# A change to a kernel

A Trainium2 kernel in Tile for eight cores. Each change is traced through the code before it is run; then its result is given, and at the end why.

## The inputs

From the reference program:

~~~python
kernel_name = 'mk_adaln_d1_jaxref_r4_bd4b18'
~~~

The reference program's inputs, by name, type and shape, before any split over the cores:

~~~text
L0_attn_x: bfloat16 [8, 1024, 256]
L0_attn_A: bfloat16 [256, 256]
L0_attn_B: bfloat16 [256, 256]
L0_attn_C: bfloat16 [256, 256]
L0_attn_gamma: bfloat16 [256]
L0_attn_beta: bfloat16 [256]
L0_ffn_wf: bfloat16 [256, 256]
L0_ffn_uf: bfloat16 [256, 256]
L0_ffn_bf: bfloat16 [256]
L0_ffn_wi: bfloat16 [256, 256]
L0_ffn_ui: bfloat16 [256, 256]
L0_ffn_bi: bfloat16 [256]
L0_ffn_wc: bfloat16 [256, 256]
L0_ffn_uc: bfloat16 [256, 256]
L0_ffn_bc: bfloat16 [256]
L0_ffn_wo: bfloat16 [256, 256]
L0_ffn_uo: bfloat16 [256, 256]
L0_ffn_bo: bfloat16 [256]
L0_ffn_in_c: bfloat16 [256]
L0_c: bfloat16 [8, 256]
L0_wmod: bfloat16 [256, 1536]
~~~

## The kernel

This version passes the check below. Lines that stand in the diff are not repeated here, as marked.

~~~python
import numpy as np
import concourse.bass as bass
from concourse import mybir
from concourse.libnrt import (
    PhysicalAddress,
    get_dma_mask_from_physical,
    logical_to_physical_core_id,
)
from concourse.masks import make_identity
F32 = mybir.dt.float32
BF16 = mybir.dt.bfloat16
ACT = mybir.ActivationFunctionType
ALU = mybir.AluOpType
P = 128
D = 256
NB = 8
S = 1024
LN_EPS = 1e-05
N_CORES = 8
CH = 8
# ... lines 21 to 30 stand in the diff
    nc = tc.nc
    out = outs[0]
    x = ins["L0_attn_x"]
    groups = [list(range(N_CORES))]
    with (
# ... lines 36 to 67 stand in the diff
            eng.dma_start(out=t[:], in_=ins[name][:, :].rearrange("(h p) i -> p h i", p=P))
            wnat[name] = t
        load_w("L0_attn_B", nc.scalar)
        load_w("L0_attn_A", nc.scalar)
        mask_tab = nc.inline_tensor(
            np.repeat((np.arange(N_CORES) > 0).astype(np.float32)[:, None], P, axis=1), name="halo_mask"
# ... lines 74 to 92 stand in the diff
            for h in range(2):
                for k in range(2):
                    nc.tensor.transpose(p[:, k, h * P : (h + 1) * P], wnat[name][:, h, k * P : (k + 1) * P], ident[:])
            t = const.tile([P, 2, D], BF16, name="T_" + name)
            if eng is nc.scalar:
                nc.scalar.copy(t[:], p[:])
            else:
                eng.tensor_copy(t[:], p[:])
            wT[name] = t
        sg8 = work.tile([NB, D], F32, name="sg8", bufs=1)
        nc.scalar.activation(sg8[:], c8[:], ACT.Sigmoid)
        s8 = work.tile([NB, D], BF16, name="s8", bufs=1)
        nc.vector.tensor_mul(s8[:], sg8[:], c8[:])
        sT = const.tile([P, 2, NB], BF16, name="sT")
        p = ps("D", [P, 2, NB], BF16)
# ... lines 108 to 320 stand in the diff
                me = int(arm) % 128
                root = logical_to_physical_core_id(lg - rank, arm.node_id_4, trn_type="TRN2")
                if rank == 0:
                    cc.wait_entry_barrier(synchronizes=[r[:] for r in recv])
                    total = sum(
# ... lines 326 to 347 stand in the diff
                            dma_engine_mask=get_dma_mask_from_physical(me, root),
                        )
~~~

## The check

Each version is built for the chip and then run in the instruction-level simulator with its race detector on. The run must end, and the outputs must be finite and agree with the reference within bounds. A version can fail by a data race, a semaphore race, a deadlock, NaN or inf, wrong values, a read of memory that it has not written, or a refusal by the build. The simulator fills memory that was never written with NaN and refuses most reads of bytes that still belong to an earlier tile. Tile gives a tile its slot at its first write; tiles of one tag take their slots in the order in which the code first writes them, while other ready work may be reordered; a deadlock over slots is found when the kernel is built.

## Change 1, to the kernel above

~~~diff
--- before.py
+++ after.py
@@ -21,10 +21,10 @@
 NCH = 16
 HALO = 3
 ROUNDS = HALO + 1
-NG = 2
-GB = NB // NG
-PIECES = 4
-PB = NB // PIECES
+HC = HALO * NB
+PIECES = ((0, 4), (4, 2), (6, 2))
+HJ = 4
+HN = HJ * NCH
 def input_shard_spec():
     return {}
 def kernel(tc, ins, outs):
@@ -36,32 +36,25 @@
         tc.tile_pool(name="const", bufs=1) as const,
         tc.tile_pool(name="work", bufs=3) as work,
         tc.tile_pool(name="psum", bufs=2, space=bass.MemoryType.PSUM) as psum,
-        tc.tile_pool(name="dram", bufs=1, space=bass.MemoryType.DRAM) as dram,
     ):
         def ps(tag, shape, dtype=F32):
             return psum.tile(shape, dtype, name="ps_" + tag, tag=tag)
-        pid = nc.partition_id()
-        xh0 = const.tile([P, D], BF16, name="xh0")
-        xh1 = const.tile([64, D], BF16, name="xh1")
-        xg = [const.tile([P, GB, D], BF16, name=f"xg{g}") for g in range(NG)]
+        pid = nc.sync.partition_id()
         start = pid * P
         hstart = (pid * P + (S - HALO * CH)) % S
         c8 = const.tile([NB, D], BF16, name="c8")
         nc.scalar.dma_start(out=c8[:], in_=ins["L0_c"][:, :])
-        for g in range(NG):
-            nc.sync.dma_start(
-                out=xg[g][:],
-                in_=x[g * GB : (g + 1) * GB, bass.ds(start, P), :].rearrange("b s d -> s b d"),
-            )
-            if g == 0:
-                for b in range(NB):
-                    pass
+        wmod = const.tile([P, 2, 6 * D], BF16, name="wmod")
+        wmod_src = ins["L0_wmod"][:, :].rearrange("(k p) n -> p k n", p=P)
+        nc.scalar.dma_start(out=wmod[:, :, 0 : 2 * D], in_=wmod_src[:, :, 0 : 2 * D])
+        xh0 = const.tile([P, D], BF16, name="xh0")
+        xh1 = const.tile([64, D], BF16, name="xh1")
+        xt = const.tile([P, CH, D], BF16, name="xt")
+        x_src = x[:, bass.ds(start, P), :].rearrange("b (s j) d -> s b j d", j=CH)
         nc.sync.dma_start(out=xh0[:], in_=x[:, bass.ds(hstart, 16), :])
+        nc.sync.dma_start(out=xt[:, 0:2, :], in_=x_src[:, :, 0:2, :])
         nc.sync.dma_start(out=xh1[:], in_=x[:, bass.ds(hstart + 16, 8), :])
-        ident = const.tile([P, P], BF16, name="ident")
-        make_identity(nc, ident[:])
-        wmod = const.tile([P, 2, 6 * D], BF16, name="wmod")
-        nc.scalar.dma_start(out=wmod[:], in_=ins["L0_wmod"][:, :].rearrange("(k p) n -> p k n", p=P))
+        nc.sync.dma_start(out=xt[:, 2:CH, :], in_=x_src[:, :, 2:CH, :])
         wnat = {}
         def load_w(name, eng):
             t = const.tile([P, 2, D], BF16, name="nat_" + name)
@@ -74,19 +67,38 @@
         )
         mask = const.tile([P, 1], F32, name="mask")
         nc.sync.dma_start(out=mask[:], in_=mask_tab[bass.ds(pid, 1), :].rearrange("o p -> p o"))
-        gam8 = const.tile([NB, D], BF16, name="gam8")
-        bet8 = const.tile([NB, D], BF16, name="bet8")
-        for t, nm in ((gam8, "L0_attn_gamma"), (bet8, "L0_attn_beta")):
-            nc.gpsimd.dma_start(out=t[:], in_=ins[nm][:].partition_broadcast(NB))
-        rows = const.tile([1, 5, D], BF16, name="rows")
+        nc.sync.dma_start(out=wmod[:, :, 2 * D :], in_=wmod_src[:, :, 2 * D :])
+        gam = const.tile([P, D], BF16, name="gam")
+        bet = const.tile([P, D], BF16, name="bet")
+        nc.sync.dma_start(out=gam[:], in_=ins["L0_attn_gamma"][:].partition_broadcast(P))
+        nc.sync.dma_start(out=bet[:], in_=ins["L0_attn_beta"][:].partition_broadcast(P))
+        rows = const.tile([P, 5, D], BF16, name="rows")
+        nc.gpsimd.memset(rows[:], 0.0)
+        load_w("L0_attn_C", nc.sync)
+        for nm in ("wf", "wi", "wc"):
+            load_w("L0_ffn_" + nm, nc.sync)
         for i, nm in enumerate(("bf", "bi", "bc", "bo", "in_c")):
-            nc.gpsimd.dma_start(out=rows[:, i, :], in_=ins["L0_ffn_" + nm][:].unsqueeze(0))
-        for nm in ("L0_attn_C", "L0_ffn_wf", "L0_ffn_wi", "L0_ffn_wc", "L0_ffn_uf", "L0_ffn_ui", "L0_ffn_uc", "L0_ffn_wo", "L0_ffn_uo"):
-            load_w(nm, nc.gpsimd)
-        ones = const.tile([1, P], BF16, name="ones")
-        nc.vector.memset(ones[:], 1.0)
-        mhalf = const.tile([P, 1], F32, name="mhalf")
+            nc.sync.dma_start(out=rows[0:1, i, :], in_=ins["L0_ffn_" + nm][:].unsqueeze(0))
+        for nm in ("uf", "ui", "uc", "wo", "uo"):
+            load_w("L0_ffn_" + nm, nc.sync)
+        ident = const.tile([P, P], BF16, name="ident")
+        make_identity(nc, ident[:])
+        mhalf = const.tile([P, 4], F32, name="mhalf")
         nc.vector.memset(mhalf[:], -0.5)
+        mvs = const.tile([P, 10, 2], F32, name="mvs")
+        nc.vector.memset(mvs[:], 1.0)
+        sel64 = const.tile([P, NB, HN], BF16, name="sel64")
+        nc.vector.tensor_copy(sel64[:], ident[:, 0:NB].unsqueeze(2).broadcast_to([P, NB, HN]))
+        selo = const.tile([P, NCH, NB], BF16, name="selo")
+        nc.vector.tensor_copy(selo[:], ident[:, 0:NB].unsqueeze(1).broadcast_to([P, NCH, NB]))
+        one0 = const.tile([P, HN], BF16, name="one0")
+        nc.vector.tensor_copy(one0[:], ident[:, 0:1].broadcast_to([P, HN]))
+        cen = const.tile([P, 2, D], BF16, name="cen")
+        nc.gpsimd.memset(cen[:], -1.0 / D)
+        for k in range(2):
+            nc.vector.tensor_add(cen[:, k, k * P : (k + 1) * P], cen[:, k, k * P : (k + 1) * P], ident[:])
+        biasr = const.tile([P, 4, D], BF16, name="biasr")
+        nc.gpsimd.memset(biasr[:], 0.0)
         wT = {}
         def transpose_w(name, eng):
             p = ps("C", [P, 2, D], BF16)
@@ -108,213 +120,258 @@
         for k in range(2):
             nc.tensor.transpose(p[:, k, :], s8[:, k * P : (k + 1) * P], ident[0:NB, 0:NB])
         nc.vector.tensor_copy(sT[:], p[:])
-        modT = const.tile([P, 4, 2, NB], F32, name="modT")
-        p = ps("D", [P, 4, 2, NB])
-        first = True
-        for pi, sl in enumerate((0, 1, 3, 4)):
-            for dk in range(2):
-                for k in range(2):
-                    lo = sl * D + dk * P
-                    nc.tensor.matmul(
-                        p[:, pi, dk, :], lhsT=wmod[:, k, lo : lo + P], rhs=sT[:, k, :],
-                        start=first, stop=(pi == 3 and dk == 1 and k == 1),
-                    )
-                    first = False
-        nc.vector.tensor_copy(modT[:], p[:])
-        for pi in (1, 3):
-            nc.vector.tensor_scalar_add(modT[:, pi], modT[:, pi], 1.0)
-        SA, CA, SB, CB = (modT[:, i] for i in range(4))
+        def mod_cols(sl, tagn):
+            t = const.tile([P, 2, 2, NB], F32, name="mod" + tagn)
+            p = ps("D", [P, 2, 2, NB])
+            for i in range(2):
+                for dk in range(2):
+                    for k in range(2):
+                        lo = (sl + i) * D + dk * P
+                        nc.tensor.matmul(p[:, i, dk, :], lhsT=wmod[:, k, lo : lo + P], rhs=sT[:, k, :],
+                                         start=(i == 0 and dk == 0 and k == 0), stop=(i == 1 and dk == 1 and k == 1))
+            nc.vector.tensor_copy(t[:, 0], p[:, 0])
+            nc.vector.tensor_scalar_add(t[:, 1], p[:, 1], 1.0)
+            return t
+        modA = mod_cols(0, "A")
         modH = const.tile([P, 2, 2, NB], F32, name="modH")
-        nc.vector.tensor_scalar_mul(modH[:], modT[:, 0:2], mask[:])
-        def ln_stats(src, rows_, tagn):
-            st = work.tile([P, 6], F32, name="st" + tagn)
+        nc.vector.tensor_scalar_mul(modH[:], modA[:], mask[:])
+        transpose_w("L0_attn_B", nc.scalar)
+        transpose_w("L0_attn_A", nc.scalar)
+        rst = const.tile([P, 10], F32, name="rst")
+        def pow_rstd(dst, var, n, tagn):
+            ve = work.tile([P, n], F32, name="ve" + tagn)
+            nc.vector.tensor_scalar_add(ve[:], var, LN_EPS)
+            nc.gpsimd.tensor_tensor(dst, ve[:], mhalf[:, 0:n], op=ALU.pow)
+        def bn(src, rows_, dst):
+            st = work.tile([P, 6], F32, name="st")
             nc.vector.bn_stats(st[:rows_], src)
-            mv = work.tile([P, 2], F32, name="mv" + tagn)
-            nc.vector.bn_aggr(mv[:rows_], st[:rows_])
-            rstd = work.tile([P, 1], F32, name="rs" + tagn)
-            ve = work.tile([P, 1], F32, name="ve" + tagn)
-            nc.vector.tensor_scalar_add(ve[:rows_], mv[:rows_, 1:2], LN_EPS)
-            nc.gpsimd.tensor_tensor(rstd[:rows_], ve[:rows_], mhalf[:rows_], op=ALU.pow)
-            return mv, rstd
-        hT = [const.tile([P, 2, CH, GB, HALO + NCH], BF16, name=f"hT{g}") for g in range(NG)]
-        transpose_w("L0_attn_B", nc.vector)
-        transpose_w("L0_attn_A", nc.scalar)
-        def halo(xt, nrow, s0, ns):
-            mv, rstd = ln_stats(xt[:nrow], nrow, "h")
-            xn = work.tile([P, D], BF16, name="xnh")
-            nc.vector.tensor_scalar(xn[:nrow], xt[:nrow], mv[:nrow, 0:1], rstd[:nrow], op0=ALU.subtract, op1=ALU.mult)
+            nc.vector.bn_aggr(dst, st[:rows_])
+        def stats_batch(lo, hi):
+            for i in range(lo, hi):
+                src, n = ((xt[:, 0, :], P), (xh0[:], P), (xh1[:], 64), *((xt[:, j, :], P) for j in range(1, CH)))[i]
+                bn(src, n, mvs[:n, i, :])
+            pow_rstd(rst[:, lo:hi], mvs[:, lo:hi, 1], hi - lo, f"s{lo}")
+        stats_batch(0, 3)
+        hT = const.tile([P, 2, CH, HC + P], BF16, name="hT")
+        def normalise(src, n, i, tagn):
+            xn = work.tile([P, D], BF16, name="xn" + tagn)
+            nc.vector.tensor_scalar(xn[:n], src, mvs[:n, i, 0:1], rst[:n, i : i + 1], op0=ALU.subtract, op1=ALU.mult)
             p = ps("C", [P, 2, P], BF16)
             for k in range(2):
-                nc.tensor.transpose(p[:, k, 0:nrow], xn[:nrow, k * P : (k + 1) * P], ident[:nrow, :nrow])
+                nc.tensor.transpose(p[:, k, 0:n], xn[:n, k * P : (k + 1) * P], ident[:n, :n])
+            return p
+        def tile_h(j):
+            p = normalise(xt[:, j, :], P, 0 if j == 0 else j + 2, "a")
+            tmp = work.tile([P, 2, P], BF16, name="tmpa")
+            nc.vector.tensor_mul(
+                tmp[:].rearrange("p k (s b) -> p k s b", b=NB), p[:].rearrange("p k (s b) -> p k s b", b=NB),
+                modA[:, 1].unsqueeze(2).broadcast_to([P, 2, NCH, NB]))
+            eng = nc.gpsimd if j % 2 else nc.vector
+            eng.tensor_add(
+                hT[:, :, j, HC:].rearrange("p k (s b) -> p k s b", b=NB),
+                tmp[:].rearrange("p k (s b) -> p k s b", b=NB),
+                modA[:, 0].unsqueeze(2).broadcast_to([P, 2, NCH, NB]))
+        def halo(src, n, i, s0, ns):
+            p = normalise(src, n, i, "h")
             w = ns * CH
             tmp = work.tile([P, 2, NB, 16], F32, name="htmp")
             for k in range(2):
                 nc.vector.tensor_mul(
-                    tmp[:, k, :, 0:w],
-                    p[:, k, 0:nrow].rearrange("p (b w) -> p b w", w=w),
-                    modH[:, 1, k, :].unsqueeze(2).broadcast_to([P, NB, w]),
-                )
-                for g in range(NG):
-                    nc.vector.tensor_add(
-                        hT[g][:, k, :, :, s0 : s0 + ns].rearrange("p j b s -> p b s j"),
-                        tmp[:, k, g * GB : (g + 1) * GB, 0:w].rearrange("p b (s j) -> p b s j", j=CH),
-                        modH[:, 0, k, g * GB : (g + 1) * GB].unsqueeze(2).unsqueeze(3).broadcast_to([P, GB, ns, CH]),
-                    )
-        halo(xh0, P, 0, 2)
-        halo(xh1, 64, 2, 1)
-        for b in range(NB):
-            g, bl = divmod(b, GB)
-            xt = xg[g][:, bl, :]
-            mv, rstd = ln_stats(xt, P, "a")
-            xn = work.tile([P, D], BF16, name="xn")
-            nc.vector.tensor_scalar(xn[:], xt, mv[:, 0:1], rstd[:], op0=ALU.subtract, op1=ALU.mult)
-            p = ps("C", [P, 2, P], BF16)
-            for k in range(2):
-                nc.tensor.transpose(p[:, k, :], xn[:, k * P : (k + 1) * P], ident[:])
-            for k in range(2):
-                dst = hT[g][:, k, :, bl, HALO:]
-                src = p[:, k, :].rearrange("p (s j) -> p j s", j=CH)
-                if k == 0:
-                    nc.scalar.activation(dst, src, ACT.Identity, scale=CA[:, k, b : b + 1], bias=SA[:, k, b : b + 1])
-                else:
-                    nc.vector.tensor_scalar(dst, src, CA[:, k, b : b + 1], SA[:, k, b : b + 1], op0=ALU.mult, op1=ALU.add)
-        p = ps("D", [NB, 2, D])
-        for i, sl in enumerate((2, 5)):
-            for k in range(2):
-                nc.tensor.matmul(p[:, i, :], lhsT=sT[:, k, :], rhs=wmod[:, k, sl * D : (sl + 1) * D],
-                                 start=(i == 0 and k == 0), stop=(i == 1 and k == 1))
-        graw = work.tile([NB, 2, D], F32, name="graw", bufs=1)
-        nc.vector.tensor_copy(graw[:], p[:])
-        gabs = work.tile([NB, 2, D], F32, name="gabs", bufs=1)
-        nc.vector.scalar_tensor_tensor(gabs[:], graw[:], -1.0, graw[:], op0=ALU.mult, op1=ALU.max)
-        nc.vector.tensor_scalar_max(gabs[:], gabs[:], 0.25)
-        gsg = work.tile([NB, 2, D], F32, name="gsg", bufs=1)
-        nc.vector.tensor_scalar(gsg[:], graw[:], 0.0, 2.0, op0=ALU.is_ge, op1=ALU.mult)
-        gcl = work.tile([NB, 2, D], F32, name="gcl", bufs=1)
-        nc.vector.scalar_tensor_tensor(gcl[:], gsg[:], -1.0, gabs[:], op0=ALU.add, op1=ALU.mult)
-        pk = const.tile([NB, 3, D], BF16, name="pk")
-        nc.vector.tensor_mul(pk[:, 0, :], gcl[:, 0, :], gam8[:])
-        nc.vector.tensor_mul(pk[:, 1, :], gcl[:, 0, :], bet8[:])
-        nc.vector.tensor_copy(pk[:, 2, :], gcl[:, 1, :])
-        pkd = dram.tile([NB, 3, D], BF16, name="pkd")
-        nc.sync.dma_start(out=pkd[:], in_=pk[:])
-        rowb = const.tile([P, NB, 3, D], BF16, name="rowb")
-        nc.sync.dma_start(out=rowb[:], in_=pkd[:].partition_broadcast(P))
-        xe = [const.tile([P, GB, D], BF16, name=f"xe{g}") for g in range(NG)]
-        for g in range(NG):
-            for bl in range(GB):
-                nc.gpsimd.tensor_add(xe[g][:, bl, :], xg[g][:, bl, :], rowb[:, g * GB + bl, 1, :])
+                    tmp[:, k, :, 0:w], p[:, k, 0:n].rearrange("p (b w) -> p b w", w=w),
+                    modH[:, 1, k, :].unsqueeze(2).broadcast_to([P, NB, w]))
+                nc.vector.tensor_add(
+                    hT[:, k, :, s0 * NB : (s0 + ns) * NB].rearrange("p j (s b) -> p b s j", b=NB),
+                    tmp[:, k, :, 0:w].rearrange("p b (s j) -> p b s j", j=CH),
+                    modH[:, 0, k, :].unsqueeze(2).unsqueeze(3).broadcast_to([P, NB, ns, CH]))
+        tile_h(0)
+        halo(xh0[:], P, 1, 0, 2)
+        halo(xh1[:], 64, 2, 2, 1)
+        stats_batch(3, 6)
+        stats_batch(6, 10)
+        for j in range(1, CH):
+            tile_h(j)
         AT, BT = wT["L0_attn_A"], wT["L0_attn_B"]
-        Hm = [const.tile([P, 2, GB, P], BF16, name=f"Hm{g}") for g in range(NG)]
-        Sin = [const.tile([P, 2, GB, NCH], BF16, name=f"Sin{g}") for g in range(NG)]
-        prev = [None] * NG
-        rest = ["L0_attn_C", "L0_ffn_wf", "L0_ffn_wi", "L0_ffn_wc", "L0_ffn_uf", "L0_ffn_ui", "L0_ffn_uc", "L0_ffn_wo", "L0_ffn_uo"]
-        for r in range(ROUNDS):
-            for j in range(CH):
-                for g in range(NG):
-                    pt = ps("AB"[g], [P, 2, GB, NCH])
-                    last = prev[g] is None
+        Hm = [const.tile([P, 2, P], BF16, name=f"Hm{j}") for j in range(CH)]
+        Sin = const.tile([P, 2, P], BF16, name="Sin")
+        G2 = P // 2
+        prev = [None] * 2
+        def rnn_step(r, j):
+            for g in range(2):
+                pt = ps("AB"[g], [P, 2, G2])
+                last = prev[g] is None
+                lo = r * NB + g * G2
+                for m in range(2):
+                    for k in range(2):
+                        nc.tensor.matmul(pt[:, m], lhsT=BT[:, k, m * P : (m + 1) * P], rhs=hT[:, k, j, lo : lo + G2],
+                                         start=(m == 0 and k == 0), stop=(last and m == 1 and k == 1))
+                if prev[g] is not None:
                     for m in range(2):
                         for k in range(2):
-                            nc.tensor.matmul(
-                                pt[:, m], lhsT=BT[:, k, m * P : (m + 1) * P], rhs=hT[g][:, k, j, :, r : r + NCH],
-                                start=(m == 0 and k == 0), stop=(last and m == 1 and k == 1),
-                            )
-                    if prev[g] is not None:
-                        for m in range(2):
-                            for k in range(2):
-                                nc.tensor.matmul(
-                                    pt[:, m], lhsT=AT[:, k, m * P : (m + 1) * P], rhs=prev[g][:, k],
-                                    start=False, stop=(m == 1 and k == 1),
-                                )
-                    if r == ROUNDS - 1:
-                        dst = Hm[g][:].rearrange("p k b (s j) -> p k b s j", j=CH)[:, :, :, :, j]
-                    elif r == ROUNDS - 2 and j == CH - 1:
-                        dst = Sin[g][:]
-                    else:
-                        hw = work.tile([P, 2, GB, NCH], BF16, name=f"hw{g}")
-                        dst = hw[:]
-                    nc.scalar.activation(dst, pt[:], ACT.Tanh)
-                    prev[g] = dst
-                if rest and j % 2 == 1:
-                    transpose_w(rest.pop(0), nc.vector)
-        CT = wT["L0_attn_C"]
-        x2 = [const.tile([P, D], BF16, name=f"x2_{b}") for b in range(NB)]
-        h2T = [const.tile([P, 2, P], BF16, name=f"h2T_{b}") for b in range(NB)]
-        for b in range(NB):
-            g, bl = divmod(b, GB)
+                            nc.tensor.matmul(pt[:, m], lhsT=AT[:, k, m * P : (m + 1) * P], rhs=prev[g][:, k],
+                                             start=False, stop=(m == 1 and k == 1))
+                if r == ROUNDS - 1:
+                    dst = Hm[j][:, :, g * G2 : (g + 1) * G2]
+                elif r == ROUNDS - 2 and j == CH - 1:
+                    dst = Sin[:, :, g * G2 : (g + 1) * G2]
+                else:
+                    dst = work.tile([P, 2, G2], BF16, name=f"hw{g}")[:]
+                nc.scalar.activation(dst, pt[:], ACT.Tanh)
+                prev[g] = dst
+        for j in range(CH):
+            rnn_step(0, j)
+        modB = mod_cols(3, "B")
+        G = const.tile([P, D], BF16, name="G")
+        Gb = const.tile([P, D], BF16, name="Gb")
+        gbr = const.tile([P, D], BF16, name="gbr")
+        sTr = const.tile([P, 2, NCH, NB], BF16, name="sTr")
+        nc.vector.tensor_copy(sTr[:], sT[:].unsqueeze(2).broadcast_to([P, 2, NCH, NB]))
+        p = ps("D", [P, 2, D])
+        for i, sl in enumerate((2, 5)):
+            for k in range(2):
+                nc.tensor.matmul(p[:, i, :], lhsT=sTr[:, k].rearrange("p s b -> p (s b)"), rhs=wmod[:, k, sl * D : (sl + 1) * D],
+                                 start=(i == 0 and k == 0), stop=(i == 1 and k == 1))
+        for i in range(2):
+            sgn = work.tile([P, D], F32, name="sgn")
+            nc.vector.tensor_scalar(sgn[:], p[:, i], 0.0, 2.0, op0=ALU.is_ge, op1=ALU.mult)
+            gab = work.tile([P, D], F32, name="gab")
+            nc.vector.scalar_tensor_tensor(gab[:], p[:, i], -1.0, p[:, i], op0=ALU.mult, op1=ALU.max)
+            nc.gpsimd.tensor_scalar_max(gab[:], gab[:], 0.25)
+            if i == 0:
+                gcl = work.tile([P, D], F32, name="gcl")
+                nc.vector.scalar_tensor_tensor(gcl[:], sgn[:], -1.0, gab[:], op0=ALU.add, op1=ALU.mult)
+                nc.gpsimd.tensor_mul(G[:], gcl[:], gam[:])
+                nc.gpsimd.tensor_mul(Gb[:], gcl[:], bet[:])
+            else:
+                nc.vector.scalar_tensor_tensor(gbr[:], sgn[:], -1.0, gab[:], op0=ALU.add, op1=ALU.mult)
+        xe = [const.tile([P, D], BF16, name=f"xe{j}") for j in range(CH)]
+        rest = ["L0_attn_C", "L0_ffn_wf", "L0_ffn_wi", "L0_ffn_wc", "L0_ffn_wo", "L0_ffn_uf", "L0_ffn_ui", "L0_ffn_uc", "L0_ffn_uo"]
+        for r in (1, 2):
+            for j in range(CH):
+                rnn_step(r, j)
+                if rest and j % 2 == 1 or r == 2 and j == 6:
+                    nm = rest.pop(0)
+                    transpose_w(nm, nc.vector)
+                    if nm == "L0_attn_C":
+                        CT = const.tile([P, 2, D], BF16, name="CTc")
+                        cm = work.tile([P, 2], F32, name="cm", bufs=1)
+                        for k in range(2):
+                            nc.vector.tensor_reduce(cm[:, k : k + 1], wT[nm][:, k, :], axis=mybir.AxisListType.X, op=ALU.add)
+                        nc.vector.tensor_scalar_mul(cm[:], cm[:], 1.0 / D)
+                        for k in range(2):
+                            nc.vector.tensor_scalar(CT[:, k, :], wT[nm][:, k, :], cm[:, k : k + 1], None, op0=ALU.subtract)
+                if r == 1:
+                    nc.gpsimd.tensor_add(xe[j][:], xt[:, j, :], Gb[:])
+        for nm in rest:
+            transpose_w(nm, nc.vector)
+        for j in range(CH):
+            rnn_step(ROUNDS - 1, j)
+        sbT = const.tile([P, 2, NB], BF16, name="sbT")
+        nc.vector.tensor_copy(sbT[:], modB[:, 0])
+        W = [wT["L0_ffn_w" + n] for n in "fico"]
+        U = [wT["L0_ffn_u" + n] for n in "fico"]
+        for h in range(2):
+            p = ps("D", [NB, 2, D])
+            for i in range(2):
+                q = 2 * h + i
+                for k in range(2):
+                    nc.tensor.matmul(p[:, i], lhsT=sbT[:, k, :], rhs=W[q][:, k, :], start=(i == 0 and k == 0), stop=False)
+                nc.tensor.matmul(p[:, i], lhsT=one0[:, 0:NB], rhs=rows[:, q, :], start=False, stop=(i == 1))
+            nc.vector.tensor_copy(biasr[0:NB, 2 * h : 2 * h + 2, :], p[:])
+        cst = [None, None]
+        p = ps("D", [P, 2, HN])
+        for k in range(2):
+            nc.tensor.matmul(p[:, k, :], lhsT=rows[:, 4, k * P : (k + 1) * P], rhs=one0[:], start=(k == 0), stop=(k == 1))
+        c0 = const.tile([P, 2, HN], BF16, name="c0")
+        nc.vector.tensor_copy(c0[:], p[:])
+        cst = [c0[:], c0[:]]
+        x2 = [const.tile([P, D], BF16, name=f"x2_{j}") for j in range(CH)]
+        h2T = [const.tile([P, 2, HJ, NCH, NB], BF16, name=f"h2T{h}") for h in range(2)]
+        def post(j):
             p = ps("D", [P, D])
             for k in range(2):
-                nc.tensor.matmul(p[:], lhsT=Hm[g][:, k, bl, :], rhs=CT[:, k, :], start=(k == 0), stop=False)
-            for k in range(2):
-                hk = work.tile([P, P], BF16, name="hk", bufs=4)
-                nc.gpsimd.tensor_copy(hk[:].rearrange("p (s j) -> p j s", j=CH), hT[g][:, k, :, bl, HALO:])
-                nc.tensor.matmul(p[:, k * P : (k + 1) * P], lhsT=hk[:], rhs=ident[:], start=False, stop=(k == 1))
-            mv, rstd = ln_stats(p[:], P, "b")
-            t2 = work.tile([P, D], F32, name="t2")
-            nc.vector.scalar_tensor_tensor(t2[:], p[:], mv[:, 0:1], rowb[:, b, 0, :], op0=ALU.subtract, op1=ALU.mult)
-            nc.vector.scalar_tensor_tensor(x2[b][:], t2[:], rstd[:], xe[g][:, bl, :], op0=ALU.mult, op1=ALU.add)
-            mv2, rstd2 = ln_stats(x2[b][:], P, "c")
+                nc.tensor.matmul(p[:], lhsT=hT[:, k, j, HC:], rhs=cen[:, k, :], start=(k == 0), stop=False)
+            for k in range(2):
+                nc.tensor.matmul(p[:], lhsT=Hm[j][:, k, :], rhs=CT[:, k, :], start=False, stop=(k == 1))
+            sq = work.tile([P, D], BF16, name="sq")
+            var = work.tile([P, 1], F32, name="var")
+            nc.scalar.activation(sq[:], p[:], ACT.Square, scale=1.0 / 16, accum_out=var[:])
+            rs = work.tile([P, 1], F32, name="rs1")
+            pow_rstd(rs[:], var[:], 1, "p")
+            t2 = work.tile([P, D], BF16, name="t2")
+            nc.vector.scalar_tensor_tensor(t2[:], p[:], rs[:], G[:], op0=ALU.mult, op1=ALU.mult)
+            nc.vector.tensor_add(x2[j][:], t2[:], xe[j][:])
+            mv = work.tile([P, 2], F32, name="mv2")
+            bn(x2[j][:], P, mv[:])
+            rs2 = work.tile([P, 1], F32, name="rs2")
+            pow_rstd(rs2[:], mv[:, 1:2], 1, "q")
+            nm = work.tile([P, 1], F32, name="nm")
+            nc.vector.scalar_tensor_tensor(nm[:], mv[:, 0:1], -1.0, rs2[:], op0=ALU.mult, op1=ALU.mult)
             xn2 = work.tile([P, D], BF16, name="xn2")
-            nc.vector.tensor_scalar(xn2[:], x2[b][:], mv2[:, 0:1], rstd2[:], op0=ALU.subtract, op1=ALU.mult)
+            nc.scalar.activation(xn2[:], x2[j][:], ACT.Identity, scale=rs2[:], bias=nm[:])
             p2 = ps("C", [P, 2, P], BF16)
             for k in range(2):
                 nc.tensor.transpose(p2[:, k, :], xn2[:, k * P : (k + 1) * P], ident[:])
-            for k in range(2):
-                if k == 0:
-                    nc.scalar.activation(h2T[b][:, k, :], p2[:, k, :], ACT.Identity, scale=CB[:, k, b : b + 1], bias=SB[:, k, b : b + 1])
-                else:
-                    nc.vector.tensor_scalar(h2T[b][:, k, :], p2[:, k, :], CB[:, k, b : b + 1], SB[:, k, b : b + 1], op0=ALU.mult, op1=ALU.add)
-        W = [wT["L0_ffn_w" + n] for n in "fic"]
-        U = [wT["L0_ffn_u" + n] for n in "fic"]
-        p = ps("D", [P, 2, P])
-        for k in range(2):
-            nc.tensor.matmul(p[:, k, :], lhsT=rows[:, 4, k * P : (k + 1) * P], rhs=ones[:], start=(k == 0), stop=(k == 1))
-        cs = work.tile([P, 2, P], BF16, name="cs", bufs=2)
-        nc.vector.tensor_copy(cs[:], p[:])
-        for t in range(NB):
-            pfi = ps("A", [P, 2, 2, P])
-            pg = ps("B", [P, 1, 2, P])
-            where = ((pfi, 0), (pfi, 1), (pg, 0))
-            for q, (pt, s) in enumerate(where):
+            nc.vector.tensor_mul(h2T[j // HJ][:, :, j % HJ], p2[:].rearrange("p k (s b) -> p k s b", b=NB),
+                                 modB[:, 1].unsqueeze(2).broadcast_to([P, 2, NCH, NB]))
+        def ffn_step(h, t):
+            pt = ps("AB"[h], [P, 3, 2, HN])
+            for q in range(3):
                 for m in range(2):
-                    nc.tensor.matmul(pt[:, s, m, :], lhsT=rows[:, q, m * P : (m + 1) * P], rhs=ones[:],
-                                     start=(q != 1 and m == 0), stop=False)
+                    ms = slice(m * P, (m + 1) * P)
+                    nc.tensor.matmul(pt[:, q, m, :], lhsT=biasr[:, q, ms], rhs=sel64[:, t, :],
+                                     start=(q == 0 and m == 0), stop=False)
                     for k in range(2):
-                        nc.tensor.matmul(pt[:, s, m, :], lhsT=W[q][:, k, m * P : (m + 1) * P], rhs=h2T[t][:, k, :], start=False, stop=False)
-            for q, (pt, s) in enumerate(where):
+                        nc.tensor.matmul(pt[:, q, m, :], lhsT=W[q][:, k, ms],
+                                         rhs=h2T[h][:, k, :, :, t].rearrange("p j s -> p (j s)"), start=False, stop=False)
+            for q in range(3):
                 for m in range(2):
                     for k in range(2):
-                        nc.tensor.matmul(pt[:, s, m, :], lhsT=U[q][:, k, m * P : (m + 1) * P], rhs=cs[:, k, :],
-                                         start=False, stop=(q >= 1 and m == 1 and k == 1))
-            gf = work.tile([P, 2, P], BF16, name="gf")
-            gi = work.tile([P, 2, P], BF16, name="gi")
-            gg = work.tile([P, 2, P], BF16, name="gg")
-            nc.scalar.activation(gf[:], pfi[:, 0], ACT.Sigmoid)
-            nc.scalar.activation(gi[:], pfi[:, 1], ACT.Sigmoid)
-            nc.scalar.activation(gg[:], pg[:, 0], ACT.Tanh)
-            fc = work.tile([P, 2, P], BF16, name="fc")
-            nc.vector.tensor_mul(fc[:], gf[:], cs[:])
-            ig = work.tile([P, 2, P], BF16, name="ig")
-            nc.vector.tensor_mul(ig[:], gi[:], gg[:])
-            cs = work.tile([P, 2, P], BF16, name="cs", bufs=2)
-            nc.vector.tensor_add(cs[:], fc[:], ig[:])
-        WO, UO = wT["L0_ffn_wo"], wT["L0_ffn_uo"]
-        osb = [const.tile([P, PB, D], BF16, name=f"osb{i}") for i in range(PIECES)]
-        recv = [const.tile([P, N_CORES, PB, D], BF16, name=f"recv{i}") for i in range(PIECES)]
-        for b in range(NB):
-            p = ps("AB"[b % 2], [P, D])
-            nc.tensor.matmul(p[:], lhsT=ones[:], rhs=rows[:, 3, :], start=True, stop=False)
-            for k in range(2):
-                nc.tensor.matmul(p[:], lhsT=h2T[b][:, k, :], rhs=WO[:, k, :], start=False, stop=False)
-            for k in range(2):
-                nc.tensor.matmul(p[:], lhsT=cs[:, k, :], rhs=UO[:, k, :], start=False, stop=(k == 1))
+                        nc.tensor.matmul(pt[:, q, m, :], lhsT=U[q][:, k, m * P : (m + 1) * P], rhs=cst[h][:, k, :],
+                                         start=False, stop=(q == 2 and m == 1 and k == 1))
+            gfi = work.tile([P, 2, 2, HN], BF16, name=f"gfi{h}")
+            gg = work.tile([P, 2, HN], BF16, name=f"gg{h}")
+            nc.scalar.activation(gfi[:], pt[:, 0:2], ACT.Sigmoid)
+            nc.scalar.activation(gg[:], pt[:, 2], ACT.Tanh)
+            fc = work.tile([P, 2, HN], BF16, name=f"fc{h}")
+            nc.vector.tensor_mul(fc[:], gfi[:, 0], cst[h])
+            ig = work.tile([P, 2, HN], BF16, name=f"ig{h}")
+            nc.vector.tensor_mul(ig[:], gfi[:, 1], gg[:])
+            cn = work.tile([P, 2, HN], BF16, name=f"cs{h}", bufs=2)
+            nc.vector.tensor_add(cn[:], fc[:], ig[:])
+            cst[h] = cn[:]
+        osb = [const.tile([P, n, D], BF16, name=f"osb{i}") for i, (_, n) in enumerate(PIECES)]
+        recv = [const.tile([P, N_CORES, n, D], BF16, name=f"recv{i}") for i, (_, n) in enumerate(PIECES)]
+        def out_tile(j):
+            h, jl = divmod(j, HJ)
+            i = max(i for i, (j0, _) in enumerate(PIECES) if j0 <= j)
+            ce = work.tile([P, 2, NCH, NB], BF16, name="ce")
+            nc.vector.tensor_copy(ce[:], cst[h][:, :, jl * NCH : (jl + 1) * NCH].unsqueeze(3).broadcast_to([P, 2, NCH, NB]))
+            p = ps("D", [P, D])
+            nc.tensor.matmul(p[:], lhsT=selo[:].rearrange("p s b -> p (s b)"), rhs=biasr[:, 3, :], start=True, stop=False)
+            for k in range(2):
+                nc.tensor.matmul(p[:], lhsT=h2T[h][:, k, jl].rearrange("p s b -> p (s b)"), rhs=W[3][:, k, :], start=False, stop=False)
+            for k in range(2):
+                nc.tensor.matmul(p[:], lhsT=ce[:, k].rearrange("p s b -> p (s b)"), rhs=U[3][:, k, :], start=False, stop=(k == 1))
             th = work.tile([P, D], BF16, name="th")
             nc.scalar.activation(th[:], p[:], ACT.Tanh)
             tg = work.tile([P, D], BF16, name="tg")
-            nc.vector.tensor_mul(tg[:], th[:], rowb[:, b, 2, :])
-            nc.vector.tensor_add(osb[b // PB][:, b % PB, :], tg[:], x2[b][:])
-        with tc.collective(replica_groups=groups, shared_outs=[r[:] for r in recv], sems=PIECES) as cc:
+            nc.vector.tensor_mul(tg[:], th[:], gbr[:])
+            nc.vector.tensor_add(osb[i][:, j - PIECES[i][0], :], tg[:], x2[j][:])
+        for j in range(HJ):
+            post(j)
+        for t in range(NB // 2):
+            ffn_step(0, t)
+            post(HJ + t)
+        for t in range(NB // 2, NB):
+            ffn_step(0, t)
+            ffn_step(1, t - NB // 2)
+        for j in range(HJ):
+            out_tile(j)
+        for t in range(NB // 2, NB):
+            ffn_step(1, t)
+        for j in range(HJ, CH):
+            out_tile(j)
+        with tc.collective(replica_groups=groups, shared_outs=[r[:] for r in recv], sems=len(PIECES)) as cc:
             for arm in tc.SwitchCoreId([mybir.EngineType.Pool, mybir.EngineType.SP], n=256):
                 lg = arm.logical
                 rank = lg % N_CORES
@@ -326,22 +383,16 @@
                         bin(get_dma_mask_from_physical(
                             logical_to_physical_core_id(lg + r, arm.node_id_4, trn_type="TRN2"), me)).count("1")
                         for r in range(1, N_CORES))
-                    for i in range(PIECES):
+                    for i, (j0, n) in enumerate(PIECES):
                         cc.wait_inc(cc.sems[i], total, acquire=[recv[i][:]])
-                    for i in range(PIECES):
-                        for bb in range(PB):
-                            b = i * PB + bb
-                            nc.sync.dma_start(out=out[b, 0:P, :], in_=osb[i][:, bb, :])
-                    for i in range(PIECES):
-                        for bb in range(PB):
-                            b = i * PB + bb
-                            nc.sync.dma_start(
-                                out=out[b, P:, :].rearrange("(r s) d -> s r d", s=P),
-                                in_=recv[i][:, 1:, bb, :],
-                            )
+                    for i, (j0, n) in enumerate(PIECES):
+                        for r in range(N_CORES):
+                            src = osb[i][:] if r == 0 else recv[i][:, r]
+                            dst = out[:, r * P : (r + 1) * P, :].rearrange("b (s j) d -> s b j d", j=CH)[:, :, j0 : j0 + n, :]
+                            nc.sync.dma_start(out=dst, in_=src)
                 else:
                     pa = PhysicalAddress.from_phys(root, node_id=arm.node_id_4)
-                    for i in range(PIECES):
+                    for i in range(len(PIECES)):
                         cc.remote_dma(
                             recv[i][:, rank], osb[i][:], remote_sem=cc.sems[i],
                             pid=pa.pnc, routing_id=pa.rid,
~~~

### Trace

1. Diff by hunk.
 - Constants: `PIECES` becomes (0,4),(4,2),(6,2); `HC`=24, `HJ`=4, `HN`=64.
 - Loads: the DRAM pool goes; `pid` comes from sync; `xt` [128,8,256] holds partition s*8+b; `wmod` arrives in two parts.
 - Constants in SBUF: `rows` on 128 partitions, `mvs`, `sel64`, `selo`, `one0`, `cen`, `biasr`.
 - Modulation: `mod_cols` on tag D; batched statistics; one `hT` of 152 columns per j.
 - RNN: tags A and B, 64 columns each; gates now come from replicated `sTr`, with the clamp read from PSUM.
 - Post, FFN and output: centred `CT`, `Square` with accumulator, `pt` [128,3,2,64], three `osb`/`recv` pairs.
 - Collective: three semaphores and output DMAs per piece and rank.

2. Loads. `x_src` is "s b j d" with s=16 and b=8, so `xt[s*8+b, j]` is x[b, start+8s+j]. The halves 0:2 and 2:8 cover all j. j and d are adjacent in DRAM, so each row is one run. `xh0` keeps its old source and (b w) order. `mask` reads with `pid` on sync, the engine that now owns it. `wmod` columns 0:512 come from the scalar queue and 512: from sync; `mod_cols(0)` reads lo up to 384+128=512. Covered.

3. Is everything in `rows`, `biasr` and `mvs` written before its matmul or vector read? `rows` is memset to 0.0, then row 0 is loaded; `biasr` is memset, then rows 0:8 are copied; `mvs` is memset to 1.0, so the 64 partitions that `xh1` leaves alone hold 1.0 when `mvs[:, 0:3, 1]` is read on all 128. `mhalf` has 4 columns and the batches use 3, 3 and 4. No unwritten byte is reached.

4. Halo and RNN indices. Halo writes columns 0:16 and 16:24; `tile_h` writes 24:152. Round r, group g reads r*8+g*64 for 64 columns: r=0 reads 0..127, r=1 8..135, r=3 24..151. At r=2, j=7 `Sin` is written, and r=3, j=0 reads it through `prev`. Scratch `hw0`/`hw1` has three slots and each value is used only one step later. No slot cycle arises.

5. PSUM space: four tags with two slots each. The largest tiles are [128,2,256] fp32 = 2048 bytes (D), 3*2*64*4 = 1536 (A, B) and 2*256*2 = 1024 (C). One bank each gives 8 banks, exactly PSUM.

6. Accumulation bits: in `ffn_step` only q=0,m=0 starts. The Trainium skill's PSUM page says a first matmul clears the bits of the whole bank over the written quadrants, and a later one without the flag overwrites where the bit is clear. All outputs have M=128, so q=1,2 overwrite on first touch, then add. The bias block has M=8 and touches quadrant 0 only, again with a single start per tile.

7. `rest`: r=1 pops at j=1,3,5,7 (4); r=2 pops at 1,3,5,6,7 (5). Nine names, nine pops, so no pop from an empty list. `CT` is made at the first pop, before `post`.

8. Mathematics of `post`. `cen` off-diagonal is -1/256 and on-diagonal 255/256, both exact in bf16. `CT` subtracts its mean over outputs. Hence `p` has row mean about zero, and `Square` with scale 1/16 accumulates p²/256, the variance. `nm` is -mean*rstd. The missing SB shift enters through `sbT` times W in `biasr`. `sel64[:, t]` picks row t. The values agree.

9. FFN order: `ffn_step(0,0)` follows `post(0..3)`, which fill all of `h2T[0]`; `ffn_step(1,0)` follows `post(7)`. `cst[0]` is final at t=7 before `out_tile(0)`. `cs0` with two slots holds the last state, since no later tile of that tag is written.

10. Collective: `remote_dma` runs once per piece into `recv[i][:, rank]`, and the root waits on `cc.sems[i]` with the same `total`, one DMA per sender per semaphore as before. Piece columns j0:j0+n tile 0..8 without overlap.

11. Gates. The removed code first ran `nc.vector.tensor_copy(graw[:], p[:])` and then used `graw` twice. The new line is `nc.vector.scalar_tensor_tensor(gab[:], p[:, i], -1.0, p[:, i], op0=ALU.mult, op1=ALU.max)`, with `p = ps("D", [P, 2, D])`. Are two tensor inputs from PSUM legal? The Trainium skill's PSUM page says a VectorE instruction may take at most one, and that with two the chip reads the second as zeros without an error. The scalar -1.0 is an immediate, so both `p[:, i]` are tensor inputs, and the exempt match pairs do not apply. No line copies `p` to SBUF between the matmul and this use.

12. Consequence of 11 if it runs as the chip does: `gab` is max(-p, 0). For a gate of +0.8 it gives 0, then 0.25 after `tensor_scalar_max`, in place of 0.8. G, Gb and gbr would all be wrong wherever a positive gate exceeds 0.25. A builder that enforces the operand rule stops before any of this.

13. Other new instructions with a PSUM input (`tensor_mul` in `tile_h`, `t2`, `h2T`) pair it with SBUF `modA`, `G` or `modB`. The GpSimd lines (`tensor_add`, `tensor_scalar_max`, `pow`) touch SBUF only. Each is within the rule.

14. Weighing: the one fault found is step 11, present on every schedule and in both trips of the i loop. A refusal at build would come first; wrong values are the alternative if nothing checks it, and a pass remains possible if the simulator reads both operands faithfully. Forecast: the build is expected to refuse the double PSUM operand.

Verdict before the run: the build refuses it (chance of passing: 40 in 100).

### Result

The version was refused by the build.

~~~text
AssertionError: scalar_tensor_tensor: in0 and in1 cannot both be in PSUM; an instruction reads at most one non-scalar input from PSUM (copy one to SBUF first)
~~~

## Trying a fix

Step 11 found this fault: the `scalar_tensor_tensor` that writes `gab[:]` takes `p[:, i]` as both in0 and in1, the two non-scalar PSUM inputs of the message. One of them has to come from SBUF, so a float32 copy `graw` of `p[:, i]` supplies it.

~~~diff
--- before.py
+++ after.py
@@ -235,5 +235,7 @@
             nc.vector.tensor_scalar(sgn[:], p[:, i], 0.0, 2.0, op0=ALU.is_ge, op1=ALU.mult)
             gab = work.tile([P, D], F32, name="gab")
-            nc.vector.scalar_tensor_tensor(gab[:], p[:, i], -1.0, p[:, i], op0=ALU.mult, op1=ALU.max)
+            graw = work.tile([P, D], F32, name="graw")
+            nc.vector.tensor_copy(graw[:], p[:, i])
+            nc.vector.scalar_tensor_tensor(gab[:], graw[:], -1.0, graw[:], op0=ALU.mult, op1=ALU.max)
             nc.gpsimd.tensor_scalar_max(gab[:], gab[:], 0.25)
             if i == 0:
~~~

Both tensor inputs now lie in SBUF and start at partition 0, and the float32 copy changes no value. The new tag `graw` takes 3 slots of 1024 bytes, 3 KiB per partition. The `const` pool is large, but by a rough sum there is room. The refusal came early in the build, so a later fault in the post, FFN or collective code, which no build has reached yet, is the main risk. Chance of passing: 66 in 100.

The patched version passed the check.

The run confirms that with `graw` in SBUF the build accepts the kernel, and that the later post, FFN and collective code passes too; the patched version was not run on a chip. The patch cures the fault for the check. It gives up the clamp's direct read of PSUM in the `gab` line, while `sgn` still reads `p[:, i]`. No other VectorE instruction in the printed code takes two tensor inputs from PSUM.

## Why change 1 failed

The rule is at most one tensor input from PSUM for each VectorE instruction; scalar operands do not count. The Trainium skill's PSUM page states it, and the builder asserts it while the instruction is emitted, so no schedule or data is involved. Before the change, `nc.vector.tensor_copy(graw[:], p[:])` moved the gates into the work pool and the clamp read `graw` twice; the change removed that copy.

On a chip. The build refuses this version, so no program exists and nothing reaches a chip.

The trace in hindsight. Step 11 decided it: it named the removed `graw` copy and applied the operand rule. Step 14 then ranked the refusal first.

Step 9 holds: no `cs0` tile is written after t=7, and the calls `ffn_step(1, 4)` to `ffn_step(1, 7)`, which follow the first `out_tile` calls, write tag `cs1`.

The result settles the doubt in step 14 whether the builder enforces the rule. The trace named no second fault, and the run of the patched version showed none.

To carry over. When a change removes a PSUM-to-SBUF copy and lets a VectorE instruction read the accumulator directly, count its tensor inputs that lie in PSUM: one tile used as both operands counts as two.
